# A change to a kernel

A Trainium2 kernel in raw Bass for eight cores. Each change is traced through the code before it is run; then its result is given, and at the end why.

## The inputs

From the reference program:

~~~python
kernel_name = 'mk_seq_postln_d1_jaxref_4096_dffe32'
def setup_inputs(seed: int = 0):
    np.random.seed(seed)
    _w = jnp.asarray
    def _L0_attn_setup():
        import jax, jax.numpy as jnp
        import numpy as np
        EMB_DIM = 4096
        N_HEADS = 32
        QKV_DIM = EMB_DIM // N_HEADS
        B, S = (4, 4096)
        key = jax.random.key(seed)
        ks = jax.random.split(key, 7)
        std = 1.0 / np.sqrt(EMB_DIM)
        x = jax.random.normal(ks[0], (B, S, EMB_DIM), dtype=jnp.float32)
        Wq = jax.random.normal(ks[1], (EMB_DIM, QKV_DIM, N_HEADS), dtype=jnp.float32) * std
        bq = jnp.zeros((QKV_DIM, N_HEADS), dtype=jnp.float32)
        Wk = jax.random.normal(ks[2], (EMB_DIM, QKV_DIM, 1), dtype=jnp.float32) * std
        bk = jnp.zeros((QKV_DIM, 1), dtype=jnp.float32)
        Wv = jax.random.normal(ks[3], (EMB_DIM, QKV_DIM, 1), dtype=jnp.float32) * std
        bv = jnp.zeros((QKV_DIM, 1), dtype=jnp.float32)
        return {'x': x, 'Wq': Wq, 'bq': bq, 'Wk': Wk, 'bk': bk, 'Wv': Wv, 'bv': bv}
    _L0_attn_in = _L0_attn_setup()
    def _L0_ffn_setup():
        import jax, jax.numpy as jnp
        import numpy as np
        SCALING = 32.0 / 16.0
        key = jax.random.key(seed)
        ks = jax.random.split(key, 7)
        B, T, D, O, R, E = (4, 2048, 4096, 4096, 16, 8)
        x = jax.random.normal(ks[0], (B, T, D), dtype=jnp.float32)
        base_W = jax.random.normal(ks[1], (O, D), dtype=jnp.float32) * D ** (-0.5)
        base_b = jax.random.normal(ks[2], (O,), dtype=jnp.float32) * 0.01
        router_W = jax.random.normal(ks[3], (2 * E - 1, D), dtype=jnp.float32) * D ** (-0.5)
        router_b = jax.random.normal(ks[4], (2 * E - 1,), dtype=jnp.float32) * 0.01
        A = jax.random.normal(ks[5], (E, R, D), dtype=jnp.float32) * D ** (-0.5)
        Bm = jax.random.normal(ks[6], (E, O, R), dtype=jnp.float32) * R ** (-0.5)
        assigned_idx = 0
        others = [i for i in range(E) if i != assigned_idx]
        expert_map = jnp.array([assigned_idx] * E + others, dtype=jnp.int32)
        return {'x': x, 'base_W': base_W, 'base_b': base_b, 'router_W': router_W, 'router_b': router_b, 'A': A, 'B': Bm, 'expert_map': expert_map}
    _L0_ffn_in = _L0_ffn_setup()
    _d = {
        "L0_attn_x": _L0_attn_in["x"],
        "L0_attn_Wq": _L0_attn_in["Wq"],
        "L0_attn_bq": _L0_attn_in["bq"],
        "L0_attn_Wk": _L0_attn_in["Wk"],
        "L0_attn_bk": _L0_attn_in["bk"],
        "L0_attn_Wv": _L0_attn_in["Wv"],
        "L0_attn_bv": _L0_attn_in["bv"],
        "L0_ffn_base_W": _L0_ffn_in["base_W"],
        "L0_ffn_base_b": _L0_ffn_in["base_b"],
        "L0_ffn_router_W": _L0_ffn_in["router_W"],
        "L0_ffn_router_b": _L0_ffn_in["router_b"],
        "L0_ffn_A": _L0_ffn_in["A"],
        "L0_ffn_B": _L0_ffn_in["B"],
        "L0_ffn_expert_map": _L0_ffn_in["expert_map"],
    }
    _x0 = _d["L0_attn_x"]
    _d["L0_attn_x"] = jax.random.normal(jax.random.fold_in(jax.random.key(seed), 1), (2, 8192, 4096), dtype=_x0.dtype)
    del _x0
    return _d
~~~

## The kernel

This version passes the check below. Parts that the changes do not touch are left out, as marked.

~~~python
from contextlib import ExitStack
import numpy as np
import ml_dtypes
import concourse.bass as bass
import concourse.mybir as mybir
from concourse.bass_utils import run_bass_kernel_spmd
F32 = mybir.dt.float32
BF16 = mybir.dt.bfloat16
I32 = mybir.dt.int32
AF = mybir.ActivationFunctionType
ALU = mybir.AluOpType
AX = mybir.AxisListType
NT = 2048
T = 16
NCH = 32
D = 4096
NHS = 16
HW = 256
SCALE_Q = 1.0 / float(np.sqrt(128.0))
EPS = 1e-5
NQP = 64
QC = 129
KO = NCH * QC
AHEAD = 7
SUMMED = 11
NSTEP = 8 * T
ZCOLS = 13 * HW
NJ = 6
def bf(a):
    return np.ascontiguousarray(a).astype(ml_dtypes.bfloat16)
class Sem:
    def __init__(self, nc, st, name):
        self.h = st.enter_context(nc.semaphore(name))
        self.n = 0
    def inc(self, instr, amount=1):
        instr.then_inc(self.h, amount)
        self.n += amount
        return self.n
class Ring:
    def __init__(self, nc, st, name, r):
        self.s = [Sem(nc, st, f"{name}{i}") for i in range(r)]
        self.r = r
        self.i = 0
    def issue(self, eng, out, in_):
        self.s[self.i % self.r].inc(eng.dma_start(out, in_), 16)
        self.i += 1
    def landed(self, eng, i):
        eng.wait_ge(self.s[i % self.r].h, 16 * (i // self.r + 1))
def ahead_order():
    order = [(0, 0), (0, 1), (1, 0), (1, 1)]
    for t in range(2, 12):
        order += [(0, t), (1, t)]
    assert len(order) == 24
    order += [(0, t) for t in range(12, 16)]
    order += [(1, t) for t in range(12, 16)]
    for h in range(2, AHEAD):
        order += [(h, t) for t in range(T)]
    return order
STEP_MMS = (15, 19, 18, 20, 17, 19, 20, 20)
def gemm_mms(n):
    more = 9 if n == 0 else -9 if n == NSTEP - 1 else 0
    return STEP_MMS[n % 8] + more
def beside_order():
    starts = [0]
    for n in range(NSTEP):
        starts.append(starts[-1] + gemm_mms(n))
    total = starts[-1] // NCH
    def at(mms):
        n = next((x for x in range(NSTEP) if starts[x + 1] > mms), NSTEP - 1)
        return n + (mms - starts[n]) / gemm_mms(n)
    left = {h: list(range(T)) for h in range(AHEAD, 12)}
    order = []
    h = AHEAD
    for j in range(total):
        s0, s1 = at(j * NCH), at((j + 1) * NCH)
        raw = [t for t in left[h] if s1 <= 8 * (t + 1) + 1 and h < SUMMED]
        has = [t for t in left[h] if s0 >= 8 * (t + 1) + 6]
        t = max(raw) if raw else min(has)
        left[h].remove(t)
        order.append((h, t, not raw))
        if not left[h]:
            h += 1
    assert h == 11, h
    return order, left[11]
BESIDE, REST = beside_order()
JOBS = [("z", h, t, False) for h, t in ahead_order()]
NA = len(JOBS)
JOBS += [("z", h, t, o) for h, t, o in BESIDE]
NB = len(JOBS)
AFTER = [("z", 11, t, True) for t in REST[:4]]
AFTER += [("ar", None, 0, True), ("z", 11, REST[4], True), ("ar", None, 1, True),
          ("z", 11, REST[5], True), ("ar", None, 2, True), ("ar", None, 3, True)]
assert len(REST) == 6
for _t in range(T):
    AFTER.append(("d", 12, _t, True))
    if _t + 4 < T:
        AFTER.append(("ar", None, _t + 4, True))
JOBS += AFTER
NJOB = len(JOBS)
RAW = {(h, t): not o for kind, h, t, o in JOBS if kind == "z"}
FIRST, FINAL = {}, {}
RAWEND = {}
STORE = {}
BY_ACT, BY_DVE, BY_AR = {}, {}, {}
for _k, (_kind, _h, _t, _o) in enumerate(JOBS):
    if _h is not None:
        FIRST.setdefault(_h, _k)
        FINAL[_h] = _k
        STORE[_k] = len(STORE)
    if _kind == "z":
        BY_ACT[_k] = len(BY_ACT)
        if not _o:
            RAWEND[_t] = _k
    elif _kind == "d":
        BY_DVE[_k] = len(BY_DVE)
    else:
        BY_AR[_k] = len(BY_AR)
NSTORE = len(STORE)
LAST_AR = max(BY_AR)
FIRST_U = tuple(range(24, 32)) + tuple(range(24))
SLOT = {h: h % 2 for h in range(14)}
SLOT[14], SLOT[15] = 2, 0
TURN = {}
for _h in range(NHS):
    TURN[_h] = sum(1 for g in range(_h) if SLOT[g] == SLOT[_h])
START = np.concatenate([[0], np.cumsum([gemm_mms(n) for n in range(NSTEP)])]).tolist()
def done_step(k):
    e = (k - NA + 1) * NCH
    return next(n for n in range(NSTEP) if START[n + 1] >= e)
W_BEFORE = {2: 2, 3: 8, 4: 20, 5: 33, 6: 46}
V_AFTER = {7: 0, 15: 1, 28: 2, 31: 3}
NZA = 8
W_TILE = {h: (done_step(FINAL[h - 2]) + 2) // 8 + 1 for h in (9, 10, 11, 12)}
assert max(W_TILE.values()) < T, W_TILE
SUM_AT = {9: W_TILE[9] + 1, 10: W_TILE[10] + 1}
Y8_FROM = 6
def row_home(t):
    if t < 6:
        return t
    return t - 6 if t < 12 else t - 4
SLOTS_U = (4, 9, 14, 19, 24, 29)
SLOTS_V = (10, 21)
PER = [0, 0, 7, 7, 7] + [8] * 9 + [3, 0]
assert sum(PER) == NJ * T
ROWS_AFTER = {0: [3], 1: [4], 2: [5], 3: [6, 7], 4: [8], 5: [9], 6: [10], 7: [11], 8: [12],
              9: [13], 10: [14], 11: [15]}
def build_program():
    nc = bass.Bass("TRN2", target_bir_lowering=False, dynamic_dma_scratch_size=4096)
    def dram(name, shape, dt=F32, kind="ExternalInput"):
        return nc.dram_tensor(name, shape, dt, kind=kind).ap()
# ... lines 151 to 163 left out
    y_d = dram("y", [NT, D], F32, "ExternalOutput")
    z_d = dram("z", [NT, ZCOLS], BF16, "Internal")
    qd_d = dram("qd", [2, 128 * 2048], BF16, "Internal")
    p = np.arange(128)
# ... lines 168 to 175 left out
    iota_h = nc.inline_tensor(bf(np.tile(io.reshape(1, 120), (128, 1))), "c_iota")
    st = ExitStack()
    with st:
        st.enter_context(nc.allow_low_precision(reason="sums in float32, rounded once as stored"))
        mk = lambda name: Sem(nc, st, name)
        base0 = ((nc.sbuf_base + 31) // 32) * 32
        top = nc.sbuf_usable_end
        mem = {}
        def place(at, *what):
            for name, n, dt in what:
                sz = n * (2 if dt is BF16 else 4)
                mem[name] = nc.alloc_sbuf_tensor_at(name, [128, n], dt, offset=at)
                at += (sz + 31) // 32 * 32
            assert at <= top, (what[-1][0], at, top)
            return at
        at = place(base0, ("xT", T * D, BF16))
        wat = at
        at = place(at, ("w0", NCH * HW, BF16), ("w1", NCH * HW, BF16))
        at = place(at, ("wr", SUMMED * HW, BF16), ("std", T, F32), ("ep2", T, F32),
                   ("p2", 2048, BF16))
        place(at - 4096, ("bqs", 32, F32))
        place(at - 4096, ("bn2", T * 54, F32), ("mv2", 2 * T, F32), ("ln2", T, F32),
              ("rs2", T, F32), ("nmn", T, F32), ("nm2", T, F32))
        regQ = at
        at = place(regQ, ("qk", T * 256, BF16))
        place(regQ, *[(f"wqs{i}", 2048, BF16) for i in range(4)])
        regT = at
        at = place(regT + 8192, ("wqk", NCH * 258, BF16), ("wv", NCH * 128, BF16),
                   ("biasqk", 256, F32))
        regV = at
        at = place(regV, ("vT", NT, BF16))
        place(at, *[(f"za{i}", HW, BF16) for i in range(NZA)])
        at = place(at, *[(f"zo{i}", HW, BF16) for i in range(4)])
        b1 = place(regT, ("qe0", 2048, BF16), ("qe1", 2048, BF16), ("p0", 2048, BF16),
                   ("p1", 2048, BF16), ("p3", 2048, BF16), ("vm0", 512, BF16),
                   ("vm1", 512, BF16), ("e0", 128, F32), ("ou0", 128, F32),
                   ("ql", 128, BF16), ("qh", 128, BF16))
        wvat = regT + 8192 + NCH * 258 * 2
        assert b1 <= wvat
        b1 = place(wvat, *[(f"km{i}{x}", 128, BF16) for i in range(2) for x in range(2)],
                   ("qm0", 128, BF16), ("qm1", 128, BF16), ("nm", 128, BF16),
                   ("nmsw", 128, BF16), ("tq0", 128, BF16), ("tq1", 128, BF16))
        after_attention = b1
        place(b1, ("t1q", 128, F32))
        b1 = place(b1, ("e1", 128, F32), ("ou1", 128, F32), ("rc", 64, F32))
        place(b1, ("x4", 512, F32))
        b1 = place(b1, ("sq", 2048, BF16))
        assert b1 <= wvat + NCH * 128 * 2
        b1 = place(b1, ("oneh", 128, BF16), ("ouh", 128, BF16), ("oneb", 128, BF16),
                   ("sx0", 128, BF16), ("sx1", 128, BF16))
        assert b1 <= regV, (b1, regV)
        place(at, ("sr0", 512, BF16), ("sr1", 256, BF16), ("var1", T, F32), ("lnv", T, F32),
              ("rst", T, F32))
        place(at + 2048, ("idm", 128, BF16), ("idf", 128, F32),
              ("sel", 6, F32), ("sxn", T, F32), ("epsc", 1, F32), ("bvc", 1, F32),
              ("bqc", 1, F32), ("kmx", 1, F32), ("kmn", 1, F32))
        c1 = place(regT, ("btb", D, BF16), ("bb8", D, BF16))
        regC = c1
        c1 = place(regC, ("arw", NCH * 143, BF16))
        c1 = place(c1, ("ars0", 143, F32), ("ars1", 143, F32), ("ars2", 143, F32))
        assert c1 <= after_attention, (c1, after_attention)
        c2 = place(regV, ("rbb", 15, F32), ("iota", 120, BF16), ("emi", 15, I32), ("emf", 15, F32),
                   ("oh", 120, F32),
                   ("lg0", 15, F32), ("lg1", 15, F32), ("nmx0", 1, F32), ("nmx1", 1, F32),
                   ("er0", 15, F32), ("er1", 15, F32), ("sme0", 1, F32), ("sme1", 1, F32),
                   ("rcp", 1, F32), ("m8", 8, F32), ("rest", 15, F32), ("ps", 15, F32),
                   ("w8x", 120, F32), ("w8", 8, F32), ("hb0", 128, BF16), ("hb1", 128, BF16))
        assert c2 <= regV + 2 * NT, (c2, regV)
        place(regC, ("w2", NCH * HW, BF16))
        f1 = regC + NCH * HW * 2
        place(f1, ("tm0", 512, F32), ("tm1", 512, F32), *[(f"yo{i}", 512, F32) for i in range(3)])
        w2at = regC
        w12n = (w2at - (wat + NCH * HW * 2)) // 2 + NCH * HW
# ... lines 249 to 254 left out
        pS = [st.enter_context(nc.psum_tensor(f"pS{i}", [128, 1024], F32)).ap() for i in range(2)]
        pN = st.enter_context(nc.psum_tensor("pN", [128, 512], F32)).ap()
        pM = st.enter_context(nc.psum_tensor("pM", [128, 512], F32)).ap()
        pF = [st.enter_context(nc.psum_tensor(f"pF{i}", [128, 512], F32)).ap() for i in range(2)]
# ... lines 259 to 261 left out
        W = [m[f"w{i}"].rearrange("p (c n) -> p c n", c=NCH) for i in range(3)]
        wqk_n = NCH * 258
        def wqk(c):
            return bass.AP(mem["wqk"], c * QC, [[wqk_n, 128], [KO + c * 128 - c * QC, 2], [1, QC]])
# ... lines 266 to 270 left out
        QE = [m["qe0"], m["qe1"]]
        PB = [m["p0"], m["p1"], m["p2"], m["p3"]]
        KM = [[m["km00"], m["km01"]], [m["km10"], m["km11"]]]
        QM = [m["qm0"], m["qm1"]]
        low_, high_ = m["sel"][:, 0:1], m["sel"][:, 1:2]
        m4_ = [m["sel"][:, 2 + j:3 + j] for j in range(4)]
        def oT(t):
            return qk[:, t, 0:128]
        def hwT(t):
            return qk[:, t, 128:256]
        def slab(h, lo, hi):
            if h in (13, 14):
                return bass.AP(w12h, (h - 13) * (w12n - NCH * HW) + lo * HW,
                               [[w12n, 128], [HW, hi - lo], [1, HW]])
            return W[SLOT[h]][:, lo:hi, :]
        def w12(c):
            return bass.AP(w12h, c * HW, [[w12n, 128], [w12n - NCH * HW, 2], [1, HW]])
        s_id = mk("s_id"); s_idm = mk("s_idm"); s_bq = mk("s_bq"); s_bqr = mk("s_bqr"); s_bqp = mk("s_bqp")
        s_bqk = mk("s_bqk"); s_bv = mk("s_bv"); s_kv = mk("s_kv"); s_wv = mk("s_wv"); s_one = mk("s_one")
        s_x = [mk(f"s_x{t}") for t in range(T)]
        s_x0 = [mk(f"s_x0_{j}") for j in range(2)]
        s_w = [[mk(f"s_w{i}_{j}") for j in range(4)] for i in range(3)]
        r_wq = Ring(nc, st, "s_wq", 4)
        s_wqr = mk("s_wqr")
        s_wr = mk("s_wr")
        s_eye = mk("s_eye")
        s_g = mk("s_g"); s_ge = mk("s_ge"); s_gd = mk("s_gd"); s_ga = mk("s_ga")
        s_bd = mk("s_bd")
        r_z = Ring(nc, st, "s_z", 4)
        r_za = Ring(nc, st, "s_za", NZA)
        s_q = mk("s_q"); s_qe = mk("s_qe"); s_vq = mk("s_vq"); s_ve = mk("s_ve")
        s_qz = mk("s_qz"); s_pz = mk("s_pz"); s_zd = mk("s_zd")
        s_km = mk("s_km"); s_vm = mk("s_vm"); s_qx = [mk(f"s_qx{i}") for i in range(2)]; s_s = mk("s_s")
        s_ex = mk("s_ex"); s_nd = mk("s_nd"); s_xt = mk("s_xt"); s_tr = mk("s_tr")
        s_xp = mk("s_xp"); s_sh = mk("s_sh"); s_qm = mk("s_qm")
        s_pp = mk("s_pp"); s_oh = mk("s_oh"); s_qd = [mk(f"s_qd{i}") for i in range(2)]
        s_dv = mk("s_dv"); s_mn = mk("s_mn"); s_sx = mk("s_sx"); s_ot = mk("s_ot"); s_fold = mk("s_fold")
        s_sq = mk("s_sq"); s_vr = mk("s_vr"); s_vs = mk("s_vs"); s_lnv = mk("s_lnv")
        s_std = mk("s_std"); s_v = mk("s_v")
        s_ar = mk("s_ar"); s_bt = mk("s_bt"); s_c3 = mk("s_c3"); s_b8 = mk("s_b8")
        s_nmx = mk("s_nmx"); s_er = mk("s_er"); s_hw = mk("s_hw"); s_ht = mk("s_ht")
        s_hte = mk("s_hte")
        s_u = mk("s_u"); s_vv = mk("s_vv"); s_ue = mk("s_ue"); s_vve = mk("s_vve")
        s_c = mk("s_c"); s_ct = mk("s_ct"); s_ca = mk("s_ca")
        s_row = [[mk(f"s_row{t}_{i}") for i in range(2)] for t in range(6)]
        s_mv = mk("s_mv"); s_l2 = mk("s_l2"); s_r2 = mk("s_r2"); s_n2 = mk("s_n2")
        s_y = mk("s_y"); s_yv = mk("s_yv"); r_y = Ring(nc, st, "s_yd", 3); r_y8 = Ring(nc, st, "s_y8", 8)
        def w_landed(eng, h, j):
            eng.wait_ge(s_w[SLOT[h]][j].h, 16 * (TURN[h] + 1))
        def evicted(eng, k):
            if k in BY_ACT:
                eng.wait_ge(s_ge.h, BY_ACT[k] + 1)
            elif k in BY_DVE:
                eng.wait_ge(s_gd.h, BY_DVE[k] + 1)
            else:
                eng.wait_ge(s_ga.h, BY_AR[k] + 1)
        def corr_jobs(t):
            return range(sum(PER[:t]), sum(PER[:t + 1]))
        with nc.Block() as blk:
            @blk.gpsimd
            def _(g):
                def load_w(h):
                    s = SLOT[h]
                    if h >= 2:
                        before = [x for x in range(h) if SLOT[x] == s][-1]
                        g.wait_ge(s_g.h, FINAL[before] + 1)
                        if before < SUMMED:
                            g.wait_ge(s_wr.h, 8 * (before + 1))
                    for j in range(4):
                        load_quarter(h, j)
                def load_quarter(h, j):
                    s_w[SLOT[h]][j].inc(g.dma_start(slab(h, 8 * j, 8 * j + 8),
                                                    wt_d[h, :, 8 * j:8 * j + 8, :]), 16)
# ... lines 344 to 349 left out
                def load_x(t):
                    for i in range(2):
                        s_x[t].inc(g.dma_start(xT[:, t, 16 * i:16 * i + 16, :],
                                               xt_d[t, :, 2048 * i:2048 * i + 2048]), 16)
# ... lines 354 to 368 left out
                for i in range(NQP):
# ... lines 370 to 374 left out
                    c, half = i // 2, i % 2
                    r_wq.issue(g, m[f"wqs{i % 4}"], wq_d[c, :, half * 2048:half * 2048 + 2048])
                load_w(7)
                g.wait_ge(s_wqr.h, NQP)
# ... lines 379 to 381 left out
                def km(a):
                    if a >= 2:
                        g.wait_ge(s_s.h, 8 * (a - 1))
                    k_ = qk[:, a, 128:256]
                    s_km.inc(g.tensor_scalar(out=KM[a % 2][0], in0=k_, scalar1=low_, scalar2=high_,
                                             op0=ALU.mult, op1=ALU.add))
                    s_km.inc(g.tensor_scalar(out=KM[a % 2][1], in0=k_, scalar1=high_, scalar2=low_,
                                             op0=ALU.mult, op1=ALU.add))
# ... lines 390 to 399 left out
                for i in range(2):
                    dst = bass.AP(mem[f"vm{i}"], 16, [[512, 128], [132, 4], [32, 4], [1, 4]])
                    s_pz.inc(g.memset(dst, 1.0))
                g.wait_ge(s_pz.h, 6)
                def vm(H):
                    a, hf = H // 2, H % 2
                    if H >= 2:
                        g.wait_ge(s_nd.h, 4 * (H - 1))
                    dst = bass.AP(mem[f"vm{H % 2}"], 0, [[512, 128], [132, 4], [32, 4], [1, 4]])
                    src = vT[:, a * 128:a * 128 + 128].rearrange(
                        "p (g f s j) -> p f s g j", g=4, f=2, s=4)[:, hf]
                    s_vm.inc(g.tensor_copy(dst, src))
                def merge(a):
                    q_ = qk[:, a, 0:128]
# ... lines 414 to 429 left out
                def spread_sx(a):
                    if a >= 2:
                        g.wait_ge(s_mn.h, a - 1)
                    s_sx.inc(g.tensor_copy(m[f"sx{a % 2}"],
                                           m["sxn"][:, a:a + 1].to_broadcast([128, 128])))
# ... lines 435 to 463 left out
                for i in range(NJ * T):
                    t, j = i // NJ, i % NJ
                    if j == 0:
                        g.wait_ge(s_row[t % 6][0].h, 16 * (t // 6 + 1))
                    if j == 3:
                        g.wait_ge(s_row[t % 6][1].h, 16 * (t // 6 + 1))
                    g.wait_ge(s_ct.h, i + 1)
                    piece = rows[t][:, j * 512:j * 512 + 512]
                    s_ca.inc(g.tensor_tensor(piece, m[f"tm{i % 2}"], piece, ALU.add))
            @blk.sync
            def _(sy):
                s_idm.inc(sy.dma_start(idm, id_h.ap()), 16)
                def store_z(k):
                    kind, h, t, o = JOBS[k]
                    evicted(sy, k)
                    ring, zo = (r_za, f"za{k % NZA}") if k < NA else (r_z, f"zo{(STORE[k] - NA) % 4}")
                    ring.issue(sy, z_d[t * 128:t * 128 + 128, h * HW:h * HW + HW], m[zo])
                for k in range(NA):
                    store_z(k)
                    if k == 0:
                        s_bv.inc(sy.dma_start(m["bvc"], bv_d.unsqueeze(1)), 16)
                    if k == 40:
                        s_id.inc(sy.dma_start(idf, idf_h.ap()), 16)
                        s_id.inc(sy.dma_start(m["sel"], sel_h.ap()), 16)
                        s_bq.inc(sy.dma_start(m["bqs"], bq_d), 16)
                        s_bqk.inc(sy.dma_start(m["biasqk"][:, 128:256],
                                               bk_d.unsqueeze(0).to_broadcast([128, 128])), 16)
                def q_out(a, hf):
                    sy.wait_ge(s_qm.h, 2 * a + hf + 1)
                    if a >= 1:
                        sy.wait_ge(s_qx[hf].h, 16 * a)
                    dst = bass.AP(qd_d.tensor, hf * 128 * 2048,
                                  [[16 * 2048, 8], [2048 + 128, 16], [1, 128]])
                    s_qd[hf].inc(sy.dma_start(dst, QM[hf]), 16)
                def q_in(a, hf):
                    sy.wait_ge(s_qd[hf].h, 16 * (a + 1))
                    if a >= 1:
                        sy.wait_ge(s_s.h, 8 * (a - 1) + 4 * hf + 4)
                    src = qd_d[hf, :].rearrange("(p n) -> p n", p=128)
                    s_qx[hf].inc(sy.dma_start(QE[hf], src), 16)
                sy.wait_ge(s_qz.h, 2)
                for hf in range(2):
                    dst = qd_d[hf, :].rearrange("(p n) -> p n", p=128)
                    s_zd.inc(sy.dma_start(dst, QE[hf]), 16)
                sy.wait_ge(s_zd.h, 32)
                for hf in range(2):
# ... lines 510 to 513 left out
                for a in range(T - 1):
                    q_moves += [(8 * a + 3, q_out, a + 1, 0), (8 * a + 3, q_out, a + 1, 1),
                                (8 * a + 4, q_in, a + 1, 0), (8 * a + 8, q_in, a + 1, 1)]
                for k in range(NA, NB):
                    while q_moves and done_step(k) >= q_moves[0][0]:
                        _, move, a, hf = q_moves.pop(0)
                        move(a, hf)
                    if k == NB - 3:
                        assert not q_moves
                        sy.wait_ge(s_vm.h, 2 * T)
                        s_c3.inc(sy.dma_start(m["iota"], iota_h.ap()), 16)
                        s_c3.inc(sy.dma_start(m["rbb"], rb_d.unsqueeze(0).to_broadcast([128, 15])), 16)
                        s_c3.inc(sy.dma_start(m["emi"], em_d.unsqueeze(0).to_broadcast([128, 15])), 16)
                    store_z(k)
                for k in range(NB, NJOB):
                    if k in STORE:
                        store_z(k)
                for i in range(NA - NZA, NA):
                    r_za.landed(sy, i)
                for i in range(NSTORE - NA - 4, NSTORE - NA):
                    r_z.landed(sy, i)
                def load_row(t):
                    if t < 6:
                        sy.wait_ge(s_vv.h, t + 1)
                    elif t < 12:
                        sy.wait_ge(s_y.h, 8 * (t - 6) + 8)
                    else:
                        sy.wait_ge(s_vv.h, t - 3)
                    r = slice(t * 128, t * 128 + 128)
                    s_row[t % 6][0].inc(sy.dma_start(rows[t][:, 0:1536], z_d[r, 0:1536]), 16)
                    s_row[t % 6][1].inc(sy.dma_start(rows[t][:, 1536:ZCOLS], z_d[r, 1536:ZCOLS]), 16)
                def store_y(t):
                    for q in range(8):
                        dst = y_d[t * 128:t * 128 + 128, q * 512:q * 512 + 512]
                        if t < Y8_FROM:
                            sy.wait_ge(s_y.h, 8 * t + q + 1)
                            r_y.issue(sy, dst, m[f"yo{(8 * t + q) % 3}"])
                        elif t < T - 1:
                            sy.wait_ge(s_y.h, 8 * t + q + 1)
                            r_y8.issue(sy, dst, y8[q])
                        else:
                            if q % 2 == 0:
                                sy.wait_ge(s_y.h, 8 * t + q // 2 + 1)
                            else:
                                sy.wait_ge(s_yv.h, q // 2 + 1)
                            r_y8.issue(sy, dst, y8[q])
                load_row(0)
                load_row(1)
# ... lines 562 to 566 left out
                for i in range(Y8_FROM * 8 - 3, Y8_FROM * 8):
                    r_y.landed(sy, i)
                for i in range((T - 1 - Y8_FROM) * 8, (T - Y8_FROM) * 8):
                    r_y8.landed(sy, i)
            @blk.tensor
            def _(te):
                def mm(k, c):
                    kind, h, t, o = JOBS[k]
                    out = pF[k % 2]
                    if c == 0:
# ... lines 577 to 584 left out
                    if k == 0 and c % 16 == 0:
                        te.wait_ge(s_x0[c // 16].h, 16)
                    if h is not None and k == FIRST[h]:
                        if c % 8 == 0:
                            w_landed(te, h, c // 8)
# ... lines 590 to 608 left out
                def values(gq):
                    bank = pN if gq % 2 == 0 else pM
                    if gq == 0:
                        te.wait_ge(s_wv.h, 32)
                    if gq >= 2:
                        te.wait_ge(s_ve.h, gq - 1)
                    for c in range(NCH):
                        ins = te.matmul(bank.rearrange("p (t n) -> p t n", t=4), wv[:, c, :],
                                        xT[:, 4 * gq:4 * gq + 4, c, :],
                                        start=(c == 0), stop=(c == NCH - 1))
                    s_vq.inc(ins)
# ... lines 620 to 671 left out
                def turn_e(H):
                    te.wait_ge(s_xt.h, H + 1)
                    if H == 0:
                        te.wait_ge(s_id.h, 32)
                        te.wait_ge(s_ve.h, 4)
                    elif H % 2 == 0:
                        te.wait_ge(s_ot.h, H // 2)
                    elif H >= 3:
                        te.wait_ge(s_vs.h, H // 2)
                    else:
                        te.wait_ge(s_dv.h, 1)
                    s_tr.inc(te.transpose(pM[:, 0:128], m[f"e{H % 2}"], idf))
                def mean_o(a):
                    te.wait_ge(s_dv.h, 2 * a + 2)
                    te.wait_ge(s_oh.h, 2 * a + 2)
                    te.wait_ge(s_sx.h, a + 1)
                    if a == 0:
                        te.wait_ge(s_idm.h, 16)
                    te.matmul(pM[:, 0:128], m["oneh"], m["ouh"], start=True, stop=False)
                    s_mn.inc(te.matmul(pM[:, 0:128], m[f"sx{a % 2}"], idm, start=False, stop=True))
                def var_x(a, after):
                    te.wait_ge(s_sq.h, a + 1)
                    te.wait_ge(s_dv.h, after)
                    te.matmul(pM[:, 0:1], m["sr1"][:, 0:128], m["oneb"][:, 0:1],
                              start=True, stop=False)
                    s_vr.inc(te.matmul(pM[:, 0:1], m["sr1"][:, 128:256], m["oneb"][:, 0:1],
                                       start=False, stop=True))
                def turn_h(t):
                    te.wait_ge(s_hw.h, t + 1)
                    if t >= 1:
                        te.wait_ge(s_hte.h, t)
                    else:
                        te.wait_ge(s_vs.h, T)
                    s_ht.inc(te.matmul(pM[:, 0:128], m[f"hb{t % 2}"], idm, start=True, stop=True))
# ... lines 706 to 750 left out
                def unit_u(t):
                    out = pF[t % 2]
                    if t < 2:
                        evicted(te, NJOB - 2 + t)
                        assert (NJOB - 2 + t) % 2 == t % 2
                    else:
                        te.wait_ge(s_ue.h, t - 1)
                    for x in range(NCH):
                        c = x if t else FIRST_U[x]
                        if t == 0:
                            if c % 8 == 0:
# ... lines 762 to 773 left out
                def unit_v(t):
                    out = pV[t % 2][:, 0:HW]
                    if t == 0:
                        te.wait_ge(s_xt.h, 2 * T)
                    elif t == 1:
                        te.wait_ge(s_hte.h, T)
                    else:
                        te.wait_ge(s_vve.h, t - 1)
                    for c in range(NCH):
# ... lines 783 to 792 left out
                def corr(i):
                    t, j = i // NJ, i % NJ
                    bank = pC[i % 4]
                    if i >= 4:
                        te.wait_ge(s_ct.h, i - 3)
                    else:
                        te.wait_ge(s_ex.h, 2 * NSTEP)
                    raw = [x for x in range(2) if RAW[(2 * j + x, t)]]
                    parts = [(0, 2, bool(raw))] if len(raw) != 1 else \
                        [(1 - raw[0], 2 - raw[0], False), (raw[0], raw[0] + 1, True)]
                    for x0, x1, fix in parts:
                        here = bank[:, x0 * HW:x1 * HW]
                        cols = slice(j * 512 + x0 * HW, j * 512 + x1 * HW)
                        ins = te.matmul(here, hwT(t), m["btb"][:, cols], start=True, stop=not fix)
                        if fix:
                            ins = te.matmul(here, oT(t), WRt[:, cols], start=False, stop=True)
                    s_c.inc(ins)
                def slot(t, q):
                    todo = corr_jobs(t)
                    if q < len(todo):
                        corr(todo[q])
                te.wait_ge(s_wr.h, 8 * SUMMED)
                unit_u(0)
                unit_u(1)
                unit_v(0)
                unit_v(1)
                for t in range(2, T):
                    unit_u(t)
                    unit_v(t)
            @blk.scalar
            def _(sc):
                def evict_z(k):
                    sc.wait_ge(s_g.h, k + 1)
                    if k < NA:
                        zo = m[f"za{k % NZA}"]
                        if k >= NZA:
                            r_za.landed(sc, k - NZA)
                    else:
                        i = STORE[k] - NA
                        zo = m[f"zo{i % 4}"]
                        if i == 0:
                            for x in range(NA - NZA, NA):
                                r_za.landed(sc, x)
                        if i >= 4:
                            r_z.landed(sc, i - 4)
                    s_ge.inc(sc.activation(zo, pF[k % 2][:, 0:HW], AF.Copy))
                def evict_v(gq):
                    if gq == 0:
                        sc.wait_ge(s_bv.h, 16)
                    sc.wait_ge(s_vq.h, gq + 1)
                    bank = pN if gq % 2 == 0 else pM
                    s_ve.inc(sc.activation(vT[:, gq * 512:gq * 512 + 512], bank, AF.Identity,
                                           bias=m["bvc"]))
                for k in range(NA):
                    evict_z(k)
                    if k in V_AFTER:
                        evict_v(V_AFTER[k])
                def expo(n):
                    sc.wait_ge(s_s.h, n + 1)
                    if n >= 4:
                        sc.wait_ge(s_nd.h, n - 3)
                    for x in range(2):
                        s_ex.inc(sc.activation(PB[n % 4][:, x * 1024:x * 1024 + 1024], pS[x],
                                               AF.Exp, scale=SCALE_Q))
                def deviation(a):
                    sc.wait_ge(s_vs.h, a + 1)
                    s_lnv.inc(sc.activation(m["lnv"][:, a:a + 1], m["var1"][:, a:a + 1], AF.Ln,
                                            bias=m["epsc"], scale=1.0 / D))
                    sc.wait_ge(s_lnv.h, a + 1)
                    s_std.inc(sc.activation(m["std"][:, a:a + 1], m["lnv"][:, a:a + 1], AF.Exp,
                                            scale=0.5))
                    s_std.inc(sc.activation(m["rst"][:, a:a + 1], m["lnv"][:, a:a + 1], AF.Exp,
                                            scale=-0.5))
                k = NA
                for n in range(NSTEP):
                    a, i = n // 8, n % 8
# ... lines 869 to 872 left out
                    if i == 2 and a >= 2:
                        deviation(a - 2)
                assert k == NB
                def router_exp(t):
                    sc.wait_ge(s_nmx.h, t + 1)
                    s_er.inc(sc.activation(m[f"er{t % 2}"], m[f"lg{t % 2}"], AF.Exp,
                                           bias=m[f"nmx{t % 2}"], accum_out=m[f"sme{t % 2}"]))
                def copy_h(t):
                    sc.wait_ge(s_ht.h, t + 1)
                    s_hte.inc(sc.activation(hwT(t), pM[:, 0:128], AF.Copy))
                deviation(T - 2)
                for k in range(NB, NJOB):
                    kind, h, t, o = JOBS[k]
                    if kind == "z":
                        evict_z(k)
# ... lines 888 to 924 left out
            def _(v):
                def put(ins):
                    s_v.inc(ins)
                def own():
                    v.wait_ge(s_v.h, s_v.n)
                def eye(h):
                    w_landed(v, h, (2 * h) // 8)
                    if h == 0:
                        v.wait_ge(s_idm.h, 16)
                    if h in (13, 14):
                        at_ = bass.AP(w12h, (h - 13) * (w12n - NCH * HW) + 2 * h * HW,
                                      [[w12n, 128], [HW + 128, 2], [1, 128]])
                    else:
                        at_ = bass.AP(mem[f"w{SLOT[h]}"], 2 * h * HW,
                                      [[NCH * HW, 128], [HW + 128, 2], [1, 128]])
                    s_eye.inc(v.tensor_tensor(at_, at_, idm.unsqueeze(1).to_broadcast([128, 2, 128]),
                                              ALU.add))
                def sum_w(h, j):
                    if j == 0:
                        v.wait_ge(s_eye.h, h + 1)
                        for q in range(4):
                            w_landed(v, h, q)
                    src = W[SLOT[h]][:, :, 64 * j:64 * j + 64].rearrange("p c n -> p n c")
                    s_wr.inc(v.reduce_sum(WRt[:, h * HW + 64 * j:h * HW + 64 * j + 64], src,
                                          axis=AX.X), 2)
                def sum_eighth(h, j):
                    if j == 0:
                        v.wait_ge(s_eye.h, h + 1)
                        for q in range(4):
                            w_landed(v, h, q)
                    src = W[SLOT[h]][:, :, 32 * j:32 * j + 32].rearrange("p c n -> p n c")
                    s_wr.inc(v.reduce_sum(WRt[:, h * HW + 32 * j:h * HW + 32 * j + 32], src,
                                          axis=AX.X))
# ... lines 958 to 982 left out
                def prep(a):
                    q_, k_ = qk[:, a, 0:128], qk[:, a, 128:256]
                    put(v.tensor_reduce(m["kmx"], k_, axis=AX.X, op=ALU.max, negate=True))
                    put(v.tensor_reduce(m["kmn"], k_, axis=AX.X, op=ALU.min, negate=True))
                    own()
                    put(v.tensor_scalar(out=m["t1q"], in0=q_, scalar1=m["kmx"], scalar2=None,
                                        op0=ALU.mult))
                    own()
                    put(v.scalar_tensor_tensor(m["nm"], q_, m["kmn"], m["t1q"], ALU.mult, ALU.min))
                    own()
                    put(v.stream_shuffle(m["nmsw"], m["nm"], swap))
                    own()
                    put(v.tensor_scalar(out=m["tq0"], in0=m["nmsw"], scalar1=high_, scalar2=None,
                                        op0=ALU.mult))
                    put(v.tensor_scalar(out=m["tq1"], in0=m["nmsw"], scalar1=low_, scalar2=None,
                                        op0=ALU.mult))
                    own()
                    s_qm.inc(v.scalar_tensor_tensor(QM[0], q_, low_, m["tq0"], ALU.mult, ALU.add))
                    s_qm.inc(v.scalar_tensor_tensor(QM[1], q_, high_, m["tq1"], ALU.mult, ALU.add))
                def bounds(a):
                    k_ = qk[:, a, 128:256]
                    put(v.tensor_reduce(m["kmx"], k_, axis=AX.X, op=ALU.max, negate=True))
                    put(v.tensor_reduce(m["kmn"], k_, axis=AX.X, op=ALU.min, negate=True))
                def shift(a):
                    q_ = qk[:, a, 0:128]
                    own()
                    put(v.tensor_scalar(out=m["t1q"], in0=q_, scalar1=m["kmx"], scalar2=None,
                                        op0=ALU.mult))
                    own()
                    put(v.scalar_tensor_tensor(m["nm"], q_, m["kmn"], m["t1q"], ALU.mult, ALU.min))
                    own()
                    if a >= 2:
                        v.wait_ge(s_qm.h, 2 * a)
                    s_sh.inc(v.stream_shuffle(m["nmsw"], m["nm"], swap))
# ... lines 1017 to 1030 left out
                                             ALU.add))
                    if t == 2:
                        eye(7)
                    if t == 10:
                        eye(8)
                    if t in (3, 5, 7, 9):
                        sum_w(7, (t - 3) // 2)
                    if t in (11, 13):
                        sum_w(8, (t - 11) // 2)
                    if t == 12:
                        v.wait_ge(s_qe.h, T - 3)
                        v.wait_ge(s_ve.h, 4)
                        prep(0)
                v.wait_ge(s_qe.h, T)
                for i in range(NA - NZA, NA):
                    r_za.landed(v, i)
                def extract(H):
                    v.wait_ge(s_nd.h, 4 * H + 4)
                    own()
                    s_xp.inc(v.tensor_tensor(m["x4"].rearrange("p (d j) -> p j d", j=4),
                                             pN.rearrange("p (j d) -> p j d", j=4),
                                             m["sel"][:, 2:6].unsqueeze(2).to_broadcast([128, 4, 128]),
                                             ALU.mult))
                    v.wait_ge(s_xp.h, H + 1)
                    s_xt.inc(v.reduce_sum(m[f"e{H % 2}"],
                                          m["x4"].rearrange("p (d j) -> p d j", j=4), axis=AX.X))
                def div(H):
                    a, hf = H // 2, H % 2
                    v.wait_ge(s_tr.h, H + 1)
                    both = pM[:, 0:128].rearrange("p (g c) -> p g c", g=4)
                    rc = m["rc"].rearrange("p (g c) -> p g c", g=4)
# ... lines 1062 to 1070 left out
                def finish_o(a):
                    v.wait_ge(s_mn.h, a + 1)
                    s_ot.inc(v.tensor_tensor(oT(a), m[f"ou{a % 2}"], pM[:, 0:128], ALU.add))
                def fold(a):
                    v.wait_ge(s_ot.h, a + 1)
                    v.wait_ge(s_g.h, RAWEND[a] + 1)
                    s_fold.inc(v.tensor_tensor(xT[:, a, :, :], xT[:, a, :, :],
                                               oT(a).unsqueeze(1).to_broadcast([128, NCH, 128]),
                                               ALU.add))
                def squares(a):
# ... lines 1081 to 1085 left out
                    for i in range(2):
# ... lines 1087 to 1094 left out
                        if i == 0:
                            put(v.tensor_tensor(half, sq[:, 0:512], sq[:, 512:1024], ALU.add))
                        else:
                            put(v.tensor_tensor(sq[:, 0:512], sq[:, 0:512], sq[:, 512:1024],
                                                ALU.add))
# ... lines 1100 to 1106 left out
                def variance(a):
                    v.wait_ge(s_vr.h, a + 1)
                    s_vs.inc(v.tensor_copy(m["var1"][:, a:a + 1], pM[:, 0:1]))
# ... lines 1110 to 1231 left out
                def norm(t):
                    own()
                    s_mv.inc(v.bn_aggr(m["mv2"][:, 2 * t:2 * t + 2], bn2[:, t, :]))
                    v.wait_ge(s_mv.h, 2 * t + 1)
                    s_mv.inc(v.tensor_scalar(out=m["nmn"][:, t:t + 1], in0=m["mv2"][:, 2 * t:2 * t + 1],
                                             scalar1=-1.0, scalar2=None, op0=ALU.mult))
                def corr_a(i):
                    t, j = i // NJ, i % NJ
                    v.wait_ge(s_c.h, i + 1)
                    if i >= 2:
                        v.wait_ge(s_ca.h, i - 1)
                    s_ct.inc(v.scalar_tensor_tensor(m[f"tm{i % 2}"], m["bb8"][:, j * 512:j * 512 + 512],
                                                    m["std"][:, t:t + 1], pC[i % 4],
                                                    ALU.mult, ALU.add))
                def corr_b(i):
                    t, j = i // NJ, i % NJ
                    v.wait_ge(s_ca.h, i + 1)
                    put(v.bn_stats(bn2[:, t, 6 * j:6 * j + 6], rows[t][:, j * 512:j * 512 + 512]))
                def end_u(t):
                    v.wait_ge(s_u.h, t + 1)
                    dst = rows[t][:, 13 * HW:15 * HW]
                    s_ue.inc(v.scalar_tensor_tensor(dst, m["bb8"][:, 13 * HW:15 * HW],
                                                    m["std"][:, t:t + 1], pF[t % 2],
                                                    ALU.mult, ALU.add))
                    v.wait_ge(s_ue.h, t + 1)
                    put(v.bn_stats(bn2[:, t, 42:48], dst))
                def end_v(t):
                    v.wait_ge(s_vv.h, t + 1)
                    dst = rows[t][:, 15 * HW:16 * HW]
                    s_vve.inc(v.scalar_tensor_tensor(dst, m["bb8"][:, 15 * HW:16 * HW],
                                                     m["std"][:, t:t + 1], pV[t % 2][:, 0:HW],
                                                     ALU.mult, ALU.add))
                    v.wait_ge(s_vve.h, t + 1)
                    put(v.bn_stats(bn2[:, t, 48:54], dst))
                def home_free(t):
                    if t < 6:
                        v.wait_ge(s_vv.h, t + 1)
                    elif t < 12:
                        v.wait_ge(s_y.h, 8 * (t - 6) + 8)
                    else:
                        v.wait_ge(s_vv.h, t - 3)
# ... lines 1273 to 1338 left out
def kernel(**inputs):
    x, shared = _stage(inputs)
    nc = build_program()
    in_maps = []
    for c in range(8):
        xc = x[c * NT:(c + 1) * NT]
        xt = np.ascontiguousarray(xc.reshape(T, 128, 32, 128).transpose(0, 3, 2, 1))
        in_maps.append(dict(shared, xt=xt.reshape(T, 128, D)))
    res = run_bass_kernel_spmd(nc, in_maps, core_ids=list(range(8)))
    out = np.concatenate([np.asarray(res.results[c]["y"]) for c in range(8)], axis=0)
    out = out.reshape(16384, 32, 128).transpose(0, 2, 1)
    return np.ascontiguousarray(out).reshape(2, 8192, D).astype(np.float32)
~~~

## The check

Each version is built for the chip and then run in the instruction-level simulator with its race detector on. The run must end, and the outputs must be finite and agree with the reference within bounds. A version can fail by a data race, a semaphore race, a deadlock, NaN or inf, wrong values, a read of memory that it has not written, or a refusal by the build. The simulator fills memory that was never written with NaN and refuses most reads of bytes that still belong to an earlier tile.

## Change 1, to the kernel above

~~~diff
--- before.py
+++ after.py
@@ -56,6 +56,7 @@
     for h in range(2, AHEAD):
         order += [(h, t) for t in range(T)]
     return order
+PAIRED = range(4, 24, 2)
 STEP_MMS = (15, 19, 18, 20, 17, 19, 20, 20)
 def gemm_mms(n):
     more = 9 if n == 0 else -9 if n == NSTEP - 1 else 0
@@ -130,6 +131,15 @@
 W_BEFORE = {2: 2, 3: 8, 4: 20, 5: 33, 6: 46}
 V_AFTER = {7: 0, 15: 1, 28: 2, 31: 3}
 NZA = 8
+ZA = {}
+_n = [0] * NZA
+for _k in range(NA):
+    if _k not in PAIRED:
+        _n[_k % NZA] += 1
+        ZA[_k] = (_k % NZA, 16 * _n[_k % NZA])
+        if _k - 1 in PAIRED:
+            ZA[_k - 1] = ZA[_k]
+            assert JOBS[_k][1:3] == (1, JOBS[_k - 1][2]) and JOBS[_k - 1][1] == 0
 W_TILE = {h: (done_step(FINAL[h - 2]) + 2) // 8 + 1 for h in (9, 10, 11, 12)}
 assert max(W_TILE.values()) < T, W_TILE
 SUM_AT = {9: W_TILE[9] + 1, 10: W_TILE[10] + 1}
@@ -204,7 +214,7 @@
                    ("biasqk", 256, F32))
         regV = at
         at = place(regV, ("vT", NT, BF16))
-        place(at, *[(f"za{i}", HW, BF16) for i in range(NZA)])
+        place(at, ("za", NZA * HW, BF16))
         at = place(at, *[(f"zo{i}", HW, BF16) for i in range(4)])
         b1 = place(regT, ("qe0", 2048, BF16), ("qe1", 2048, BF16), ("p0", 2048, BF16),
                    ("p1", 2048, BF16), ("p3", 2048, BF16), ("vm0", 512, BF16),
@@ -297,7 +307,7 @@
         s_g = mk("s_g"); s_ge = mk("s_ge"); s_gd = mk("s_gd"); s_ga = mk("s_ga")
         s_bd = mk("s_bd")
         r_z = Ring(nc, st, "s_z", 4)
-        r_za = Ring(nc, st, "s_za", NZA)
+        s_za = [mk(f"s_za{i}") for i in range(NZA)]
         s_q = mk("s_q"); s_qe = mk("s_qe"); s_vq = mk("s_vq"); s_ve = mk("s_ve")
         s_qz = mk("s_qz"); s_pz = mk("s_pz"); s_zd = mk("s_zd")
         s_km = mk("s_km"); s_vm = mk("s_vm"); s_qx = [mk(f"s_qx{i}") for i in range(2)]; s_s = mk("s_s")
@@ -317,6 +327,9 @@
         s_y = mk("s_y"); s_yv = mk("s_yv"); r_y = Ring(nc, st, "s_yd", 3); r_y8 = Ring(nc, st, "s_y8", 8)
         def w_landed(eng, h, j):
             eng.wait_ge(s_w[SLOT[h]][j].h, 16 * (TURN[h] + 1))
+        def za_landed(eng, k):
+            i, n = ZA[k]
+            eng.wait_ge(s_za[i].h, n)
         def evicted(eng, k):
             if k in BY_ACT:
                 eng.wait_ge(s_ge.h, BY_ACT[k] + 1)
@@ -476,8 +489,14 @@
                 def store_z(k):
                     kind, h, t, o = JOBS[k]
                     evicted(sy, k)
-                    ring, zo = (r_za, f"za{k % NZA}") if k < NA else (r_z, f"zo{(STORE[k] - NA) % 4}")
-                    ring.issue(sy, z_d[t * 128:t * 128 + 128, h * HW:h * HW + HW], m[zo])
+                    dst = z_d[t * 128:t * 128 + 128, h * HW:h * HW + HW]
+                    if k >= NA:
+                        r_z.issue(sy, dst, m[f"zo{(STORE[k] - NA) % 4}"])
+                    elif k - 1 in PAIRED:
+                        s_za[k % NZA].inc(sy.dma_start(z_d[t * 128:t * 128 + 128, 0:2 * HW],
+                                                       m["za"][:, (k - 1) % NZA * HW:(k - 1) % NZA * HW + 2 * HW]), 16)
+                    elif k not in PAIRED:
+                        s_za[k % NZA].inc(sy.dma_start(dst, m["za"][:, k % NZA * HW:k % NZA * HW + HW]), 16)
                 for k in range(NA):
                     store_z(k)
                     if k == 0:
@@ -529,7 +548,7 @@
                     if k in STORE:
                         store_z(k)
                 for i in range(NA - NZA, NA):
-                    r_za.landed(sy, i)
+                    za_landed(sy, i)
                 for i in range(NSTORE - NA - 4, NSTORE - NA):
                     r_z.landed(sy, i)
                 def load_row(t):
@@ -824,15 +843,15 @@
                 def evict_z(k):
                     sc.wait_ge(s_g.h, k + 1)
                     if k < NA:
-                        zo = m[f"za{k % NZA}"]
+                        zo = m["za"][:, k % NZA * HW:k % NZA * HW + HW]
                         if k >= NZA:
-                            r_za.landed(sc, k - NZA)
+                            za_landed(sc, k - NZA)
                     else:
                         i = STORE[k] - NA
                         zo = m[f"zo{i % 4}"]
                         if i == 0:
                             for x in range(NA - NZA, NA):
-                                r_za.landed(sc, x)
+                                za_landed(sc, x)
                         if i >= 4:
                             r_z.landed(sc, i - 4)
                     s_ge.inc(sc.activation(zo, pF[k % 2][:, 0:HW], AF.Copy))
@@ -1043,7 +1062,7 @@
                         prep(0)
                 v.wait_ge(s_qe.h, T)
                 for i in range(NA - NZA, NA):
-                    r_za.landed(v, i)
+                    za_landed(v, i)
                 def extract(H):
                     v.wait_ge(s_nd.h, 4 * H + 4)
                     own()
~~~

### Trace

1. Hunks in order.
 - `PAIRED = range(4, 24, 2)`: job indices 4, 6, ..., 22.
 - `ZA`: a map from job k below NA to (semaphore index, count), with an assert on neighbours.
 - SBUF: eight tensors `za0..za7` become one `za` of NZA * HW bf16 at the same offset.
 - Semaphores: `r_za` (ring of 8) becomes the list `s_za` of 8; `za_landed` reads `ZA`.
 - `store_z`: a paired even job issues nothing, the following odd job stores two blocks, and the others store one.
 - The waits in sync, scalar (`evict_z`, twice) and vector change from `r_za.landed` to `za_landed`.

2. Which jobs are paired? `ahead_order` gives indices 0 to 3 as (0,0), (0,1), (1,0), (1,1). Then `for t in range(2, 12): order += [(0, t), (1, t)]` gives 4 = (0,2), 5 = (1,2), 6 = (0,3), ..., 22 = (0,11), 23 = (1,11). Each even index from 4 to 22 is head 0 and its successor is head 1 of the same t. A job is `("z", h, t, False)`, so `[1:3]` is (h, t). For k=5 the assert compares (1,2) with (1,2) and 0 with 0; for k=23 it compares (1,11) with (1,11). It holds for all ten pairs. Index 24 has k-1 = 23, which is not in the range, so it is a single store.

3. Table `ZA`. NA = 24 + 4 + 4 + 5*16 = 112, so each slot has 14 jobs. The loop skips k in PAIRED, so their own slot's counter does not advance.
 - Slot 0: k=0 gives 16; 8 and 16 are paired; 24 gives 32; the last, 104, gives 16*12 = 192.
 - Slot 4: 4, 12 and 20 are paired; 28 gives 16; 108 gives 176.
 - Slot 5: 5, 13, 21 give 16, 32, 48; 109 gives 224.
 - ZA[4] = ZA[5] = (5,16), ZA[8] = ZA[9] = (1,32), ZA[16] = ZA[17] = (1,48), ZA[20] = ZA[21] = (5,48), ZA[22] = ZA[23] = (7,48).

 Every k below 112 gets an entry: even paired ones from the successor, all others directly. Do the increments match? `store_z` increments `s_za[k % NZA]` by 16 for exactly the k that are not in PAIRED, in rising k, which is the rule of the counter. The counts agree.

4. Operands of the pair store. Source: `m["za"][:, (k - 1) % NZA * HW:... + 2 * HW]`. For k=5 this is columns 1024 to 1536, slots 4 and 5; for k=7 it is 1536 to 2048, the end of the 2048-column tensor; for k=9 it is 0 to 512. k-1 is even, so no pair wraps past slot 7. Destination: `z_d[t*128:t*128+128, 0:2 * HW]`, columns 0 to 512, which is heads 0 and 1 in that order. Source and destination are both [128, 512] bf16, so no cast is asked of the sync queue, which the Trainium skill's DMA page restricts to GpSimd. `t` is taken from JOBS[k], equal to that of k-1 by the assert. The values land where the two single stores put them.

5. Is the data of both halves written when the pair store goes out? `evicted(sy, k)` stands at the top of `store_z`, ahead of the branch. For k=5 it waits for `s_ge` to reach 6, and for k=4 it has already waited for 5. The increments ride on the activations themselves: `s_ge.inc(sc.activation(zo, ...))`. The Trainium skill's PSUM page states that engine-attached updates fire on completion and that the ScalarE queue is strict FIFO. Count 6 therefore means evictions 0 to 5 are done, and slots 4 and 5 are both written by name `za` before the read.

6. Can an eviction overwrite a slot that a store still reads? `evict_z` waits `za_landed(sc, k - NZA)` from k=8 on.
 - k=8 writes slot 0 after (0,16), the store of job 0.
 - k=12 writes slot 4 after (5,16), the pair store of 4 and 5, the only reader of slot 4 so far.
 - k=13 writes slot 5 after the same count.
 - k=16 writes slot 0 after (1,32), the pair store issued at job 9.
 - k=24 writes slot 0 after (1,48), the pair store at 17.
 - k=28 writes slot 4 after (5,48), the pair store at 21.
 - k=32 waits (0,32), the single store of 24.
 - k=111 waits ZA[103], slot 7's preceding count.

 The previous reader is named by the wait in each case.

7. Can two stores in flight on one semaphore fill each other's count? The DMA page warns about this: one semaphore per in-flight slot, since partial increments of a later DMA can meet an earlier wait. On `s_za[5]`, the store at 13 is issued after eviction 13, which waited for 16 from the store at 5. On `s_za[1]`, the store at 25 follows eviction 25, which waited for (1,48); the repeated wait of eviction 24 on that count also comes earlier on scalar. On the even semaphores the reuse wait changes: the store at 24 on `s_za[0]` follows eviction 24, which waited on `s_za[1]`. The earlier increment of `s_za[0]` came from job 0 and was waited for by eviction 8, earlier on the same scalar queue. On `s_za[2]`, job 2's 16 is awaited by eviction 10, and job 26 increments next. `s_za[4]` and `s_za[6]` have no increment before 28 and 30. So at most one DMA is outstanding per semaphore whenever a wait can pass.

8. Can the delayed even store form a cycle? Job 4's data leaves with job 5. Eviction 5 needs only `s_g` of 6, with no landing wait since 5 < 8. Eviction 12 is the first that needs that store, and sync issues it after eviction 5. In the middle, the pair of 16 and 17 is issued after eviction 17, which needs (1,32) from the store at 9; eviction 24 needs it. No wait refers to a store that depends on that same or a later eviction. The small loads at `k == 0` and `k == 40` keep their place in the sync loop.

9. Final waits. Sync, scalar at i == 0 and vector wait for k = 104 to 111, one per semaphore, at the totals 192, 224, 208, 224, 176, 224, 176, 224 for slots 0 to 7. From step 3: slot 2 loses 10 and 18 (12 left, 192); slot 4 loses 4, 12, 20 (11, 176); slot 6 loses 6, 14, 22 (11, 176). Slot 2 is thus 192, not 208, which corrects the list just given. Computed by the code's own counter, these totals equal the increments issued, so none is out of reach.

10. Does `load_row` still follow every paired store? Sync waits for the last eight directly. An earlier store such as the one at 5 was waited for by scalar before eviction 12, and sync waited for eviction 12 through `s_ge`. The chain reaches `rows[t][:, 0:1536] <- z_d`. The same chain covers the overlay of `zo`, `sr0` and `var1` by `za`, whose users wait for all eight semaphores.

11. Space and names. `za` is 8*256*2 = 4096 bytes, the same as eight 512-byte pieces, at the same offset and with `at` not advanced. It ends at `at + 2048` after `zo`, where `idm` begins. The semaphore count and names are unchanged. The lines building `m` are left out; other entries such as `m["biasqk"][:, 128:256]` are sliced the same way. No printed line still names `r_za` or `za{i}`.

12. Weighing. No fault follows from the printed lines. The riskiest new access is the write of slot 4 at eviction 12 while a 512-column store may still read it; `ZA[_k - 1] = ZA[_k]` with `za_landed(sc, k - NZA)` closes it. The forecast is that the version ends with correct values.

Verdict before the run: it passes the check (chance of passing: 95 in 100).

### Result

The version passed the check. It also gave the right result on a Trainium2 chip.

## Why change 1 passed

A near version read memory that it had not written, or went out of bounds:

~~~text
RuntimeError: Attempt to read data for sbuf tensor zp2_76 (id: 39) accessed memory that's potentially conflicting with
  - za4_70 (line 197, 
~~~

From that version to this one:

~~~diff
--- before.py
+++ after.py
@@ -215,6 +215,5 @@
         regV = at
         at = place(regV, ("vT", NT, BF16))
-        place(at, *[(f"za{i}", HW, BF16) for i in range(NZA)])
-        place(at, *[(f"zp{i}", 2 * HW, BF16) for i in range(NZA // 2)])
+        place(at, ("za", NZA * HW, BF16))
         at = place(at, *[(f"zo{i}", HW, BF16) for i in range(4)])
         b1 = place(regT, ("qe0", 2048, BF16), ("qe1", 2048, BF16), ("p0", 2048, BF16),
@@ -496,7 +495,7 @@
                     elif k - 1 in PAIRED:
                         s_za[k % NZA].inc(sy.dma_start(z_d[t * 128:t * 128 + 128, 0:2 * HW],
-                                                       m[f"zp{k % NZA // 2}"]), 16)
+                                                       m["za"][:, (k - 1) % NZA * HW:(k - 1) % NZA * HW + 2 * HW]), 16)
                     elif k not in PAIRED:
-                        s_za[k % NZA].inc(sy.dma_start(dst, m[f"za{k % NZA}"]), 16)
+                        s_za[k % NZA].inc(sy.dma_start(dst, m["za"][:, k % NZA * HW:k % NZA * HW + HW]), 16)
                 for k in range(NA):
                     store_z(k)
@@ -845,5 +844,5 @@
                     sc.wait_ge(s_g.h, k + 1)
                     if k < NA:
-                        zo = m[f"za{k % NZA}"]
+                        zo = m["za"][:, k % NZA * HW:k % NZA * HW + HW]
                         if k >= NZA:
                             za_landed(sc, k - NZA)
~~~

The easiest place to break is the two-block store. The sync queue now reads 512 columns that two ScalarE activations wrote, and the simulator must know those bytes under the name being read.

Here there is one tensor, `("za", NZA * HW, BF16)`. `evict_z` writes a 256-column slice of `m["za"]`, and the pair store reads `m["za"][:, (k - 1) % NZA * HW:(k - 1) % NZA * HW + 2 * HW]`. For k=5 that is columns 1024 to 1536, written by evictions 4 and 5, and `evicted(sy, k)` waits for both.

The near version placed `zp{i}` over `za{i}` at the same offset, wrote through `za` and stored the pairs through `zp`. At k=5, `k % NZA // 2` is 2, so the store read `zp2` over bytes owned by `za4`, the pair in the message. The rule comes from the message and the check: most reads of bytes belonging to another tensor are refused, and this store's read is one of them. No chip run of that version is shown.

The other risk is reuse. `ZA[_k - 1] = ZA[_k]` makes the wait for an even slot name the semaphore of the pair store, so eviction 12 waits for (5, 16) before rewriting slot 4.

The trace in hindsight. The forecast was right. Step 5 decided it for the near version's fault: slots 4 and 5 are "both written by name `za` before the read". Steps 6 and 7 closed reuse and shared counts.

One false number: step 9 lists "192, 224, 208, 224" for slots 0 to 3. Slot 2 skips jobs 10 and 18, so 12 stores give 192; the same step corrects it. The other totals recount correctly.

Step 11 on `m` rests partly on left-out lines, and its search for leftover names covers only the printed ones; step 10 rests on left-out lines for `sr0`, which no printed line uses after its placement. The passing run settles both for the simulator; the chip run gave right values.

To carry over. When separate staging buffers are merged so that one DMA reads several of them, check that the writers and the DMA use the same tensor name, since this simulator refuses most reads through one tensor of bytes written through another at the same address, such a DMA's included, and that each slot's reuse wait names the merged store's semaphore.
